# A change to a kernel

A Trainium2 kernel in raw Bass. Each change is traced through the code before it is run; then its result is given, and at the end why.

## The inputs

From the reference program:

~~~python
kernel_name = 'mk_macaron_d1_jaxref_r8_2a159a'
~~~

The reference program's inputs, by name, type and shape:

~~~text
L0_attn_xq: float32 [2, 2048, 128]
L0_attn_time_mix_k: float32 [1, 1, 128]
L0_attn_time_mix_v: float32 [1, 1, 128]
L0_attn_time_mix_r: float32 [1, 1, 128]
L0_attn_time_mix_g: float32 [1, 1, 128]
L0_attn_time_decay: float32 [16]
L0_attn_time_faaaa: float32 [16]
L0_attn_W_r: float32 [128, 128]
L0_attn_W_k: float32 [128, 128]
L0_attn_W_v: float32 [128, 128]
L0_attn_W_g: float32 [128, 128]
L0_attn_W_o: float32 [128, 128]
L0_attn_ln_w: float32 [128]
L0_attn_ln_b: float32 [128]
L0_ffn_ln1_g: float32 [128]
L0_ffn_ln1_b: float32 [128]
L0_ffn_attn_w: float32 [128, 128]
L0_ffn_ln2_g: float32 [128]
L0_ffn_ln2_b: float32 [128]
L0_ffn_gate_w: float32 [8, 128]
L0_ffn_gate_proj: float32 [8, 512, 128]
L0_ffn_up_proj: float32 [8, 512, 128]
L0_ffn_down_proj: float32 [8, 128, 512]
~~~

## The kernel

This version passes the check below. Parts that the changes do not touch are left out, as marked.

~~~python
from contextlib import ExitStack
import concourse.bass as bass
from concourse import mybir
F32 = mybir.dt.float32
I32 = mybir.dt.int32
ALU = mybir.AluOpType
ACT = mybir.ActivationFunctionType
AX = mybir.AxisListType.X
P = 128
C = 128
HALVES = 2
SEQ = 2048
T = SEQ // P
GROUP = 4
G = T // GROUP
E = 8
INTER = 512
CH = INTER // P
TOP = 2
HEADS = 16
HD = C // HEADS
HQ = 32 // HD
EPS = 1e-5
XT = (SEQ * TOP + E * (P - 1)) // P
SLOTS = XT * P
# ... lines 26 to 30 left out
NQ = T // AG
QUADS = C // 32
NA = HALVES * NQ
VQ = HQ * (32 + HD)
# ... lines 35 to 41 stand in the diff
COLS = ("ln1_g", "ln1_b", "ln2_g", "ln2_b", "mix_r", "mix_k", "mix_v", "mix_g", "decay", "ln_w", "ln_b")
# ... lines 43 to 52 stand in the diff
    return rows_ready(*FRONT[n]) <= n - 2
class Chain:
    def __init__(self, eng, sem, base=0):
        self.eng, self.sem, self.base, self.n = eng, sem, base, 0
    def step(self, ins):
        ins.then_inc(self.sem, 1)
        self.n += 1
# ... lines 60 to 76 stand in the diff
    return isinstance(n, int)
def macaron(nc, x_in, consts_in, cols_in, rows_in, bonus_in, weights_in, gate_in, wg_in, wu_in, wd_in, out):
    with ExitStack() as ctx:
        def sb(name, shape, dt=F32):
            return ctx.enter_context(nc.sbuf_tensor(name, shape, dt))
        def sem(name):
            return ctx.enter_context(nc.semaphore(name))
        bank = [ctx.enter_context(nc.psum_tensor(f"bank{i}", [P, 512], F32)) for i in range(8)]
        X = sb("X", [P, HALVES * T, C])
        H = sb("H", [P, HALVES * T, C])
# ... lines 87 to 92 left out
        wg = sb("wg", [P, E * INTER])
        wu = sb("wu", [P, E * INTER])
        wd = sb("wd", [P, E * INTER])
# ... lines 96 to 121 left out
        pick = sb("pick", [P, TOP, T, E])
        both = sb("both", [P, T, E])
        best = sb("best", [P, TOP, T])
        first = sb("first", [P, T])
# ... lines 126 to 128 left out
        share = sb("share", [P, HALVES, TOP, T])
        counts = sb("counts", [P, E, T])
# ... lines 131 to 135 left out
        ends = sb("ends", [P, E])
        start = sb("start", [P, E])
# ... lines 138 to 146 stand in the diff
        mix = slots_io[:].rearrange("p (m i) -> p m i", m=4)
        xsT = sb("xsT", [P, 2, P])
        shared = sb("shared", [P, 2 * HEADS * P])
        sg, hid, hidT, n1T = (shared[:, i * 2 * INTER:(i + 1) * 2 * INTER].rearrange("p (b i) -> p b i", b=2)
                         for i in range(4))
        att = shared[:].rearrange("p (b h i) -> p b h i", b=2, h=HEADS)
        Y = sb("Y", [P, TOP, T, C])
        n2a = sb("n2a", [P, T, C])
        n2 = (n2a[:], Y[:, 1])
        zero = Y[:, 0, 0:SLOTS // FILL // P, :]
# ... lines 157 to 164 left out
        amv = sb("amv", [P, HALVES * T, 2])
        abn = sb("abn", [P, T, 6])
        aroot = sb("aroot", [P, HALVES * T])
        arstd = sb("arstd", [P, HALVES * T])
# ... lines 169 to 179 left out
        add = sb("add", [P, AG, C])
# ... lines 181 to 186 left out
        slot_rows = [nc.dram_tensor(f"slot_rows{h}", (SLOTS, C), F32, kind="Internal").ap() for h in range(HALVES)]
        y_rows = [nc.dram_tensor(f"y_rows{h}", (SLOTS, C), F32, kind="Internal").ap() for h in range(HALVES)]
        s_x = [sem(f"x_loaded{g}") for g in range(HALVES * G)]
        s_small = sem("small_loaded")
        s_big = sem("expert_weights_loaded")
        s_zero = sem("zero_ready")
        s_filled = sem("slots_filled")
        s_dve = sem("vector_step")
        s_pool = sem("gpsimd_step")
        s_var = sem("variances")
        s_root = sem("roots")
        s_n1 = sem("n1_ready")
        s_n1p = sem("n1_transposed")
        s_n1T = sem("n1T_ready")
        s_proj = sem("proj_done")
        s_var2 = sem("variances2")
        s_root2 = sem("roots2")
        s_n2 = sem("n2_ready")
        s_n2p = sem("n2_transposed")
        s_n2T = sem("n2T_ready")
        s_logit = sem("logits_done")
        s_h = sem("h_ready")
        s_cntc = sem("counts_copied")
        s_logc = sem("logits_copied")
# ... lines 211 to 214 left out
        s_table = sem("slots_ready")
        s_scat = [sem(f"rows_scattered{h}") for h in range(HALVES)]
        s_load = [sem(f"slot_rows_loaded{k}") for k in range(4)]
        s_xp = sem("xs_transposed")
        s_xT = sem("xsT_ready")
# ... lines 220 to 225 left out
        s_yc = sem("y_copied")
        s_store = [sem(f"y_stored{k}") for k in range(4)]
# ... lines 228 to 244 left out
        s_kp = sem("k_rows_projected")
# ... lines 246 to 264 left out
        s_z = sem("z_ready")
        s_o = sem("attn_out_done")
# ... lines 267 to 274 stand in the diff
        def _(sp):
            sp.dma_start(consts[:], consts_in).then_inc(s_small, 16)
            sp.dma_start(cols[:], cols_in).then_inc(s_small, 16)
            sp.dma_start(weights[:], weights_in).then_inc(s_small, 16)
            sp.dma_start(gate[:], gate_in).then_inc(s_small, 16)
            sp.dma_start(rows[:], rows_in).then_inc(s_small, 16)
            sp.dma_start(bonus[:], bonus_in).then_inc(s_small, 16)
            for g in range(HALVES * G):
                sp.dma_start(X[:, g * GROUP:(g + 1) * GROUP, :],
                             x_in[g * GROUP * P:(g + 1) * GROUP * P, :].rearrange("(t p) c -> p t c", p=P)
                             ).then_inc(s_x[g], 16)
            sp.wait_ge(s_zero, 1)
            for h in range(HALVES):
                for q in range(FILL):
                    n = SLOTS // FILL
                    sp.dma_start(slot_rows[h][q * n:(q + 1) * n, :].rearrange("(p a) c -> p a c", p=P),
# ... lines 291 to 314 stand in the diff
                    t = half * T + g * GROUP
                    sp.dma_start(out[t * P:(t + GROUP) * P, :].rearrange("(t p) c -> p t c", p=P),
                                 X[:, t:t + GROUP, :]).then_inc(s_out, 16)
            sp.wait_ge(s_out, 16 * HALVES * G)
        @block.gpsimd
        def _(pool):
# ... lines 321 to 323 left out
            def scatter(run):
                layer, half = RUNS[run]
                if layer == 0:
                    pool.wait_ge(s_filled, 16 * FILL * HALVES)
                pool.wait_ge(s_table, run + 1)
                for t in range(T):
                    for k in range(TOP):
                        pool.indirect_dma_start(
                            slot_rows[half], bass.IndirectOffsetOnAxis(slot[:, half, k, t:t + 1], 0),
                            n2[half][:, t, :], None).then_inc(s_scat[half], 16)
# ... lines 334 to 342 stand in the diff
                            Y[:, k, t, :], None, y_rows[half],
                            bass.IndirectOffsetOnAxis(slot[:, half, k, t:t + 1], 0)
                        ).then_inc(s_got[t // GROUP], 16)
            def combine(run, g):
                layer, half = RUNS[run]
                t0 = half * T + g * GROUP
                xg = X[:, t0:t0 + GROUP, :]
                hg = H[:, t0:t0 + GROUP, :]
                pool.wait_ge(s_got[g], 16 * GROUP * TOP * (run + 1))
                link.step(pool.tensor_scalar(hg, hg, 0.5, None, ALU.mult))
                for k in range(TOP):
                    for t in range(g * GROUP, (g + 1) * GROUP):
                        link.step(pool.tensor_scalar(Y[:, k, t, :], Y[:, k, t, :], share[:, half, k, t:t + 1], None,
                                                     ALU.mult))
                link.wait()
                link.step(pool.tensor_tensor(xg, xg, hg, ALU.add))
                link.wait()
                link.step(pool.tensor_tensor(xg, xg, Y[:, 0, g * GROUP:(g + 1) * GROUP, :], ALU.add))
                link.wait()
                pool.tensor_tensor(xg, xg, Y[:, 1, g * GROUP:(g + 1) * GROUP, :], ALU.add).then_inc(s_comb, 1)
# ... lines 363 to 366 left out
            for g in range(G):
                combine(1, g)
# ... lines 369 to 371 left out
            gather(3)
        @block.scalar
# ... lines 374 to 379 stand in the diff
                        h_out(s - 1)
# ... lines 381 to 389 stand in the diff
                act.wait_ge(s_var, m + 1)
                act.activation(root[:, m % 2], var2[:, m % 2], ACT.Sqrt).then_inc(s_root, 1)
            def n1_out(m, src, dst=n1T):
                act.wait_ge(s_n1p, m + 1)
                act.activation(dst[:, m % 2, :], src[:], ACT.Identity,
                               bias=col("ln1_b"), scale=col("ln1_g")).then_inc(s_n1T, 1)
            def h_out(m):
                act.wait_ge(s_n1, m + 1)
                t0 = RUNS[m // G][1] * T + m % G * GROUP
                for t in range(GROUP):
                    ins = act.activation(H[:, t0 + t, :], X[:, t0 + t, :], ACT.Identity,
                                         bias=shift[:, m % 2, t:t + 1], scale=rstd[:, m % 2, 0, t:t + 1])
                ins.then_inc(s_hn, 1)
            def n2_rows(m):
                layer, half = RUNS[m // G]
                s, t0 = m % G, half * T + m % G * GROUP
                if layer and s == 0:
                    act.wait_ge(s_scat[half], 16 * TOP * T * layer)
                    if half:
                        act.wait_ge(s_comb, 2 * G)
                act.wait_ge(s_rstd2, m + 1)
                for t in range(GROUP):
                    ins = act.activation(n2[half][:, s * GROUP + t, :], H[:, t0 + t, :], ACT.Identity,
                                         bias=shift2[:, m % 2, t:t + 1], scale=rstd2[:, m % 2, t:t + 1])
                ins.then_inc(s_n2, 1)
            def roots2(m):
                act.wait_ge(s_var2, m + 1)
                act.activation(root2[:, m % 2], mv2[:, m % 2, :, 1], ACT.Sqrt).then_inc(s_root2, 1)
            def n2_out(m, src):
                act.wait_ge(s_n2p, m + 1)
                act.activation(n2T[:, m % 2, :], src[:], ACT.Identity,
                               bias=col("ln2_b"), scale=col("ln2_g")).then_inc(s_n2T, 1)
# ... lines 422 to 442 stand in the diff
                act.wait_ge(s_tabv, 1)
                act.activation(w_chunk[:], negd_col[:], ACT.Exp, scale=float(P))
                act.activation(w_since[:], const("iota"), ACT.Exp, scale=negd_col[:])
                act.activation(w_until[:], negd_row[:], ACT.Exp, scale=const("left"))
                for h in range(HEADS):
                    ins = act.activation(wm[:, h, :], const("gap"), ACT.Exp, scale=negd_row[:, h * HD:h * HD + 1])
# ... lines 449 to 452 left out
            def attention():
# ... lines 454 to 456 left out
                def step(n, p):
                    q = 1 - p
                    prep = not known(n) or n + 1 < NA
                    close = not known(n) or 1 <= n <= NA
                    front = group_no(FRONT[n]) if known(n) and n in FRONT else None
                    front_end = group_no(FRONT_END[n]) if known(n) and n in FRONT_END else None
                    if close:
# ... lines 464 to 469 left out
                        act.activation(yroot[:], bank[4][:, 0:AT], ACT.Sqrt, bias=const("eps")).then_inc(s_yroot, 1)
# ... lines 471 to 475 left out
                    if prep:
# ... lines 477 to 479 left out
                        else:
                            act.wait_ge(s_XT, n + 1)
                            act.activation(xT[:, q, 0:1], xT[:, p, AT:AT + 1], ACT.Copy,
                                           scale=0.0 if known(n) and n == NQ - 1 else 1.0)
# ... lines 484 to 501 left out
                    if front is not None:
                        n1_out(front, bank[5], n2T)
                    if prep:
                        act.wait_ge(s_rk, n + 2)
                        for l in range(HQ):
                            ins = act.activation(rx[:, q, :, l, :], rT[:], ACT.Copy, scale=const("heads4")[:, l:l + 1])
# ... lines 508 to 511 left out
                        for a in range(AG):
                            act.activation(v_own(q, a),
                                           bank[6][:, a * C:(a + 1) * C].rearrange("p (q l d) -> p q l d", l=HQ, d=HD),
                                           ACT.Copy)
                        act.activation(gT[:, q], bank[6][:, AT:2 * AT], ACT.Silu).then_inc(s_vg, 1)
                    if front is not None:
                        h_out(front)
                    if not known(n) or 0 <= n < NA:
                        act.wait_ge(s_av, n * 2 + 2)
                        act.activation(yT[:], bank[4][:, 0:AT], ACT.Copy, scale=1.0 / HD).then_inc(s_y8, 1)
                    if front is not None:
                        roots2(front)
                attention_steps(act, step)
            act.wait_ge(s_small, 16 * 6)
# ... lines 526 to 535 stand in the diff
                return 16 * ((base + n - 2) // 4)
            return n * 4 + (4 * (base - 2 - rest))
        @block.vector
        def _(dve):
            link = Chain(dve, s_dve)
            def norm_stats(run, s):
                n = run * G + s
                par = n % 2
                t0 = RUNS[run][1] * T + s * GROUP
                if run == 0 or run == 1:
                    dve.wait_ge(s_x[run * G + s], 16)
                link.wait()
                for t in range(GROUP):
                    link.step(dve.bn_stats(bn[:, t, :], X[:, t0 + t, :]))
                link.wait()
                for t in range(GROUP):
                    link.step(dve.bn_aggr(mv[:, par, t, :], bn[:, t, :]))
                link.wait()
                link.step(dve.tensor_scalar(var2[:, par, 0, :], mv[:, par, :, 1], EPS, None, ALU.add))
                dve.tensor_scalar(var2[:, par, 1, :], mv[:, par, :, 1], 1.0 + EPS, EPS * EPS,
                                  ALU.mult, ALU.add).then_inc(s_var, 1)
                link.wait()
            def norm_apply(run, s):
                n = run * G + s
                par = n % 2
                t0 = RUNS[run][1] * T + s * GROUP
                dve.wait_ge(s_root, n + 1)
                if n >= 2:
                    dve.wait_ge(s_hn, n - 1)
                link.step(dve.reciprocal(rstd[:, par], root[:, par]))
                link.wait()
                dve.scalar_tensor_tensor(shift[:, par], mv[:, par, :, 0], -1.0, rstd[:, par, 0, :],
                                         ALU.mult, ALU.mult)
                if n >= 2:
                    dve.wait_ge(s_n1p, n - 1)
                for t in range(GROUP):
                    ins = dve.tensor_scalar(n1[:, par, t, :], X[:, t0 + t, :], mv[:, par, t, 0:1],
                                            rstd[:, par, 1, t:t + 1], ALU.subtract, ALU.mult)
                ins.then_inc(s_n1, 1)
            def add_proj(run, s, src=None):
                n = run * G + s
                par = n % 2
                t0 = RUNS[run][1] * T + s * GROUP
                dve.wait_ge(s_proj, n + 1)
                dve.wait_ge(s_hn, n + 1)
                link.wait()
                hg = H[:, t0:t0 + GROUP, :]
                src = src or bank[2 + par]
                dve.tensor_tensor(hg, hg, src[:].rearrange("p (t c) -> p t c", c=C), ALU.add).then_inc(s_h, 1)
                dve.wait_ge(s_h, n + 1)
                for t in range(GROUP):
                    link.step(dve.bn_stats(bn[:, t, :], H[:, t0 + t, :]))
                link.wait()
                for t in range(GROUP):
                    link.step(dve.bn_aggr(mv2[:, par, t, :], bn[:, t, :]))
                link.wait()
                dve.tensor_scalar(mv2[:, par, :, 1], mv2[:, par, :, 1], EPS, None, ALU.add).then_inc(s_var2, 1)
            def norm2_scale(run, s):
                n = run * G + s
                par = n % 2
                dve.wait_ge(s_root2, n + 1)
                if n >= 2:
                    dve.wait_ge(s_n2, n - 1)
                link.step(dve.reciprocal(rstd2[:, par], root2[:, par]))
                link.wait()
                dve.scalar_tensor_tensor(shift2[:, par], mv2[:, par, :, 0], -1.0, rstd2[:, par],
                                         ALU.mult, ALU.mult).then_inc(s_rstd2, 1)
            def logits(run, s, src=bank[6]):
                n = run * G + s
                dve.wait_ge(s_logit, n + 1)
                dve.tensor_copy(L[:, s * GROUP:(s + 1) * GROUP, :],
                                src[:, 0:GROUP * E].rearrange("p (t e) -> p t e", e=E)).then_inc(s_logc, 1)
# ... lines 608 to 615 left out
            def route_picks(run):
                layer, half = RUNS[run]
                rank = per_expert(const("rank"))
                dve.wait_ge(s_logc, (run + 1) * G)
# ... lines 620 to 637 left out
            def route_counts(run, src):
                dve.wait_ge(s_count, run + 1)
                link.wait()
                dve.tensor_copy(counts[:], src[:, T * E:2 * T * E].rearrange("p (t e) -> p e t", e=E))
                dve.tensor_copy(ahead[:], src[:, 0:T * E].rearrange("p (t e) -> p t e", e=E)).then_inc(s_cntc, 1)
            def route_slots(run):
                layer, half = RUNS[run]
# ... lines 645 to 649 left out
                link.step(dve.tensor_tensor(share[:, half, 1], share[:, half, 0], wexp[:], ALU.mult))
                dve.wait_ge(s_cntc, run + 1)
                ones = ones_et[:].rearrange("p e t -> p (e t)")
                link.step(dve.tensor_tensor_scan(cum[:].rearrange("p e t -> p (e t)"), ones,
                                                 counts[:].rearrange("p e t -> p (e t)"), 0.0, ALU.mult, ALU.add))
                link.wait()
                link.step(dve.tensor_tensor(over[:], cum[:, :, T - 1:T].broadcast_to([P, E, T]),
                                            const("limit").unsqueeze(1).broadcast_to([P, E, T]), ALU.is_gt))
# ... lines 658 to 664 left out
                link.step(dve.tensor_tensor(cum[:], cum[:], counts[:], ALU.subtract))
# ... lines 666 to 668 left out
                link.step(dve.scalar_tensor_tensor(slot_e[:], per_expert(start[:]), float(P), slot_e[:],
                                                   ALU.mult, ALU.add))
                for k in range(TOP):
                    link.wait()
# ... lines 673 to 707 stand in the diff
                    if not known(n) or n >= 2:
                        j = (base + k - 2) % 4
                        dve.wait_ge(s_y, n + (base - 1))
# ... lines 711 to 719 stand in the diff
                dve.wait_ge(s_got[g], 16 * GROUP * TOP * (run + 1))
                xg = X[:, t0:t0 + GROUP, :]
# ... lines 722 to 724 left out
                for k in range(TOP):
                    for t in range(GROUP):
                        ins = dve.scalar_tensor_tensor(
                            X[:, t0 + t, :], Y[:, k, g * GROUP + t, :], share[:, half, k, g * GROUP + t:g * GROUP + t + 1],
# ... lines 729 to 734 left out
            def combined_stats(run, g):
                half = RUNS[run][1]
                dve.wait_ge(s_comb, run * G + g + 1)
                link.wait()
                for t in range(g * GROUP, (g + 1) * GROUP):
                    link.step(dve.bn_stats(abn[:, t, :], X[:, half * T + t, :]))
                link.wait()
                for t in range(g * GROUP, (g + 1) * GROUP):
                    link.step(dve.bn_aggr(amv[:, half * T + t, :], abn[:, t, :]))
# ... lines 744 to 761 left out
            def attention():
                attn_variances(0, T)
# ... lines 764 to 770 stand in the diff
                    for q in range(4):
                        dve.wait_ge(s_sc, n * 8 + (4 * c + q + 1))
# ... lines 773 to 785 left out
                def kv_blocks(n):
# ... lines 787 to 789 left out
                    dve.tensor_tensor(add[:], bank[6][:, 0:AT].rearrange("p (a c) -> p a c", a=AG),
                                      const("block").unsqueeze(1).broadcast_to([P, AG, C]), ALU.mult
# ... lines 792 to 803 left out
                def step(n, p):
# ... lines 805 to 834 left out
                    if prep:
# ... lines 836 to 838 left out
                        if not known(n) or n >= 0:
                            dve.wait_ge(s_kp, n + 1)
# ... lines 841 to 844 left out
                    if not known(n) or 2 <= n < NA + 2:
# ... lines 846 to 848 left out
                        dve.tensor_tensor(xg, xg, bank[7][:, 0:AT].rearrange("p (a c) -> p a c", a=AG),
                                          ALU.add).then_inc(s_xa, 1)
# ... lines 851 to 867 left out
                    if prep:
# ... lines 869 to 871 left out
                        dve.wait_ge(s_kp, n + 2)
# ... lines 873 to 876 left out
                    if front:
                        add_proj(*front, bank[5])
                    if run is not None:
                        route_slots(run)
                def stats(n, run, g):
                    dve.wait_ge(s_xa, rows_ready(run, g))
                    norm_stats(run, g)
                def mean(n, a):
                    return amv[:, bass.ds(n * AG + (AG + a), 1), 0]
                def rs(n, a):
                    return arstd[:, bass.ds(n * AG + (AG + a), 1)]
                attention_steps(dve, step)
            def combine_stats(g):
                combine(0, g)
# ... lines 891 to 893 left out
            link.wait()
            link.step(dve.memset(ones_et[:, :, 0:1], 0.0))
# ... lines 896 to 906 stand in the diff
        def _(pe):
            def fronts():
                for s in range(1, HALVES * G + 4):
                    if 0 <= s - 2 < HALVES * G:
                        m = s - 2
# ... lines 912 to 922 stand in the diff
                            pe.wait_ge(s_logc, m)
                        gate_logits(m, bank[6])
                    if 0 <= s - 3 < HALVES * G:
                        m = s - 3
# ... lines 927 to 932 stand in the diff
                            pe.wait_ge(s_cntc, run)
                        count(run, bank[7])
            def n1_turn(m, dst):
                pe.wait_ge(s_n1, m + 1)
                for t in range(GROUP):
                    mm = pe.transpose(dst[:, t * P:(t + 1) * P], n1[:, m % 2, t, :], ident)
                mm.then_inc(s_n1p, 1)
            def project(m, dst, src=n1T):
                pe.wait_ge(s_n1T, m + 1)
                for t in range(GROUP):
                    mm = pe.matmul(dst[:, t * C:(t + 1) * C], src[:, m % 2, t * P:(t + 1) * P],
                                   weight("proj"), start=True, stop=True)
                mm.then_inc(s_proj, 1)
            def n2_turn(m, dst):
                pe.wait_ge(s_n2, m + 1)
                half, s = RUNS[m // G][1], m % G
                for t in range(GROUP):
                    mm = pe.transpose(dst[:, t * P:(t + 1) * P], n2[half][:, s * GROUP + t, :], ident)
                mm.then_inc(s_n2p, 1)
            def gate_logits(m, dst):
                pe.wait_ge(s_n2T, m + 1)
                for t in range(GROUP):
                    mm = pe.matmul(dst[:, t * E:(t + 1) * E], n2T[:, m % 2, t * P:(t + 1) * P],
                                   gate[:], start=True, stop=True)
                mm.then_inc(s_logit, 1)
            def count(run, dst):
                pe.wait_ge(s_pick, run + 1)
                flat = both[:].rearrange("p t e -> p (t e)")
# ... lines 961 to 992 stand in the diff
                        for c in range(CH):
# ... lines 994 to 1001 stand in the diff
                        for c in range(CH):
# ... lines 1003 to 1011 stand in the diff
                            pe.wait_ge(s_att, n * 8 + (4 * c + q - 3))
                        pe.matmul(bank[q][:], kz[:, p, q, c * P:(c + 1) * P],
                                  rx[:, p, c].rearrange("p l i -> p (l i)"),
                                  start=True, stop=True).then_inc(s_sc, 1)
                def kv(n, p):
                    pe.wait_ge(s_kw, n + 1)
                    pe.wait_ge(s_vg, n + 1)
                    if not known(n) or n + 1 < NA:
# ... lines 1020 to 1039 left out
                def step(n, p):
# ... lines 1041 to 1067 left out
                    if not known(n) or 2 <= n < NA + 2:
# ... lines 1069 to 1071 left out
                        elif n > NA:
                            pe.wait_ge(s_xa, n - 2)
# ... lines 1074 to 1079 left out
                    if front_end is not None:
                        pe.wait_ge(s_h, front_end + 1)
# ... lines 1082 to 1087 left out
                    if prep:
                        pe.wait_ge(s_mix, n + 2)
                        if not known(n) or n >= 2:
                            pe.wait_ge(s_xa, n - 1)
# ... lines 1092 to 1099 left out
                    if known(n) and n in ROUTE:
                        pe.wait_ge(s_logc, (ROUTE[n] + 1) * G)
                        count(ROUTE[n], bank[5])
                    if front is not None:
                        pe.wait_ge(s_logc, front)
                        pe.wait_ge(s_cntc, front // G)
                        n1_turn(front, bank[5])
                    if prep:
# ... lines 1108 to 1119 left out
                        mm.then_inc(s_kp, 1)
                    if front is not None:
                        project(front, bank[5], n2T)
                    if core:
                        chunk_out(n, p, 1)
                attention_steps(pe, step)
# ... lines 1126 to 1135 stand in the diff
    p = np.arange(P)
    def put(name, v):
        a, b = CONST[name]
        c[:, a:b] = v
    put("ident", np.eye(P))
    put("before", p[:, None] < p[None, :])
    put("ones", 1.0)
    put("later", p[None, :] > p[:, None])
    put("gap", np.maximum(p[None, :] - p[:, None] - 1, 0))
    put("iota", p[None, :])
    put("block", p[:, None] // HD == p[None, :] // HD)
    put("centre", np.eye(P) - (p[:, None] // HD == p[None, :] // HD) / HD)
    put("average", (p[:, None] // HD == p[None, :] // HD) / HD)
    put("eps", EPS)
    put("heads4", (p[:, None] // HD) % HQ == np.arange(HQ)[None, :])
# ... lines 1151 to 1157 stand in the diff
    import concourse.bacc as _bacc
    from concourse import mybir as _mybir
    from concourse.bass_utils import run_bass_kernel_spmd as _run
# ... lines 1161 to 1164 left out
    arrays = {
        "x": get("attn_xq").reshape(HALVES * SEQ, C),
# ... lines 1167 to 1174 left out
        "wg": get("ffn_gate_proj").transpose(2, 0, 1).reshape(C, E * INTER),
        "wu": get("ffn_up_proj").transpose(2, 0, 1).reshape(C, E * INTER),
        "wd": get("ffn_down_proj").reshape(E, C, CH, P).transpose(3, 0, 2, 1).reshape(P, E * INTER),
# ... lines 1178 to 1188 left out
~~~

## The check

Each version is built for the chip and then run in the instruction-level simulator with its race detector on. The run must end, and the outputs must be finite and agree with the reference within bounds. A version can fail by a data race, a semaphore race, a deadlock, NaN or inf, wrong values, a read of memory that it has not written, or a refusal by the build. The simulator fills memory that was never written with NaN and refuses most reads of bytes that still belong to an earlier tile. The race detector takes semaphore waits and drains, with what follows from them, as order. Queue order serves between TensorE's matmuls and transposes, except in the row-tile case below; on another engine it does not order a compute instruction's write after an earlier compute instruction's read, whatever the distance. It also counts as data races, when nothing orders them, two engines on one PSUM bank and 32-partition quadrant, reads included; two matmuls from different row tiles of one tiling mode into one bank and quadrant; and two Pool instructions in which different Q7 cores both read or both write the same 16 partitions, the cores being counted from each operand's start partition. A wait on an engine's compute instruction covers its earlier compute instructions. Most reads of SBUF or PSUM bytes last written under another tensor's name are refused, padding included.

## Change 1, to the kernel above

~~~diff
--- before.py
+++ after.py
@@ -35,7 +35,7 @@
 CONST = {}
 _at = 0
 for _name, _width in (("ident", P), ("before", P), ("ones", P), ("later", P), ("gap", P), ("iota", P),
-                      ("block", P), ("centre", P), ("average", P), ("eps", 1), ("heads4", HQ), ("left", 1), ("rank", E), ("limit", T), ("tile", XT + 1)):
+                      ("block", P), ("centre", P), ("average", P), ("eps", 1), ("heads4", HQ), ("left", 1), ("rank", E), ("limit", T), ("tile", XT)):
     CONST[_name] = (_at, _at + _width)
     _at += _width
 NCONST = _at
@@ -43,10 +43,13 @@
 ROWS = ("decay",)
 WEIGHTS = ("proj", "r", "k", "v", "g", "o")
 COMBINE = {6: 0, 8: 1, 10: 2, 12: 3}
-FRONT = {7: (2, 0), 8: (2, 1), 9: (2, 2), 10: (2, 3), 13: (3, 0), 14: (3, 1), 15: (3, 2), NA + 1: (3, 3)}
+FRONT = {7: (2, 0), 8: (2, 1), 9: (2, 2), 10: (2, 3), 13: (3, 0), 14: (3, 1), 15: (3, 2)}
 FRONT_END = {n + 1: front for n, front in FRONT.items()}
-ROUTE = {11: 2, NA + 2: 3}
-LAST = NA + 2
+ROUTE = {11: 2}
+LAST_FRONT = (3, 3)
+PE_PARTS = {0: "n1_turn", 1: "project", 4: "n2_turn", 5: "logits", 7: "count"}
+ACT_PARTS = {0: "n1_out", 2: "roots2", 3: "n2_rows", 4: "n2_out", 7: "top_exp"}
+DVE_PARTS = {1: "add_proj", 2: "scale", 5: "logits", 6: "picks", 7: "counts", 9: "slots"}
 def rows_ready(run, g):
     return run % HALVES * NQ + (g + 1) * GROUP // AG
 def early(n):
@@ -60,17 +63,20 @@
     def wait(self):
         if self.base + self.n:
             self.eng.wait_ge(self.sem, self.base + self.n)
-def steps(eng, first, lo, hi, last, unroll, step):
-    assert (hi - lo) % unroll == 0
-    for n in range(first, lo):
-        step(n, n % unroll)
-    with eng.Fori(0, (hi - lo) // unroll) as i:
-        for k in range(unroll):
-            step(i * unroll + (lo + k), (lo + k) % unroll)
-    for n in range(hi, last + 1):
-        step(n, n % unroll)
+def steps(eng, first, loops, last, unroll, step):
+    n = first
+    for lo, hi in loops:
+        assert (hi - lo) % unroll == 0
+        for m in range(n, lo):
+            step(m, m % unroll)
+        with eng.Fori(0, (hi - lo) // unroll) as i:
+            for k in range(unroll):
+                step(i * unroll + (lo + k), (lo + k) % unroll)
+        n = hi
+    for m in range(n, last + 1):
+        step(m, m % unroll)
 def attention_steps(eng, step):
-    steps(eng, -1, 2, 6, LAST, 2, step)
+    steps(eng, -1, ((2, 6),), NA + 1, 2, step)
 def group_no(group):
     return group[0] * G + group[1]
 def known(n):
@@ -138,9 +144,9 @@
         slot_e = sb("slot_e", [P, T, E])
         slot_f = sb("slot_f", [P, TOP, T])
         slot = sb("slot", [P, HALVES, TOP, T], I32)
-        done_e = sb("done_e", [P, XT + 1, E])
-        tile_ef = sb("tile_ef", [P, XT + 1])
-        tile_e = sb("tile_e", [P, HALVES, XT + 1], I32)
+        done_e = sb("done_e", [P, XT, E])
+        tile_ef = sb("tile_ef", [P, XT])
+        tile_e = sb("tile_e", [P, HALVES * XT], I32)
         slots_io = sb("slots_io", [P, 8 * C])
         xs = slots_io[:, 0:4 * C].rearrange("p (k c) -> p k c", k=4)
         ys = slots_io[:, 4 * C:8 * C].rearrange("p (k c) -> p k c", k=4)
@@ -267,8 +273,9 @@
         s_xa = sem("attn_added")
         block = ctx.enter_context(nc.Block())
         RUNS = [(0, 0), (0, 1), (1, 0), (1, 1)]
-        NXT = XT
-        LO, HI, UN = 3, 35, 4
+        TILES = HALVES * XT
+        UN = 4
+        LO, MID, HI = (3, 11), (XT - 4, XT + 4), TILES - 3
         def v_own(q, a):
             return vz[:, q, a].rearrange("p q (l x) -> p q l x", l=HQ)[:, :, :, 0:HD]
         @block.sync
@@ -291,24 +298,33 @@
                                  zero).then_inc(s_filled, 16)
             for dst, src in ((wg, wg_in), (wu, wu_in), (wd, wd_in)):
                 sp.dma_start(dst[:], src).then_inc(s_big, 16)
-            for run, (layer, half) in enumerate(RUNS):
-                base = run * NXT
-                sp.wait_ge(s_scat[half], 16 * TOP * T * (layer + 1))
-                if run == 2:
-                    sp.wait_ge(s_kp, NA)
+            for layer in range(2):
+                base = layer * TILES
+                def place(n):
+                    half = n // XT if known(n) else second
+                    return half, n * P + (-half * SLOTS)
                 def load(n, k):
                     if not known(n) or base + n >= 4:
                         sp.wait_ge(s_xp, n + (base - 3))
-                    sp.dma_start(xs[:, k, :], slot_rows[half][bass.ds(n * P, P), :]).then_inc(s_load[k], 16)
+                    half, at = place(n)
+                    sp.dma_start(xs[:, k, :], slot_rows[half][bass.ds(at, P), :]).then_inc(s_load[k], 16)
                 def store(n, k):
                     sp.wait_ge(s_yc, n + (base + 1))
-                    sp.dma_start(y_rows[half][bass.ds(n * P, P), :], ys[:, k, :]).then_inc(s_store[k], 16)
+                    half, at = place(n)
+                    sp.dma_start(y_rows[half][bass.ds(at, P), :], ys[:, k, :]).then_inc(s_store[k], 16)
                 def step(n, k):
-                    if not known(n) or n < NXT:
+                    if known(n) and n in (0, XT):
+                        sp.wait_ge(s_scat[n // XT], 16 * TOP * T * (layer + 1))
+                    if known(n) and n == 0 and layer:
+                        sp.wait_ge(s_kp, NA)
+                    if not known(n) or n < TILES:
                         load(n, (base + k) % 4)
                     if not known(n) or n >= 5:
                         store(n - 5, (base + k - 5) % 4)
-                steps(sp, 0, 5, 37, NXT + 4, 4, step)
+                second = 0
+                steps(sp, 0, ((5, XT - 2),), XT + 5, UN, step)
+                second = 1
+                steps(sp, XT + 6, ((XT + 6, TILES - 5),), TILES + 4, UN, step)
             for half in range(HALVES):
                 for g in range(G):
                     sp.wait_ge(s_comb, (2 + half) * G + g + 1)
@@ -334,9 +350,10 @@
             def gather(run):
                 layer, half = RUNS[run]
                 for k in range(4):
-                    pool.wait_ge(s_store[k], 16 * len([n for n in range((run + 1) * NXT) if n % 4 == k]))
+                    pool.wait_ge(s_store[k], 16 * len([n for n in range((run + 1) * XT) if n % 4 == k]))
                 if run:
                     pool.wait_ge(s_comb, run * G)
+                pool.wait_ge(s_scat[1], 16 * TOP * T * (layer + 1))
                 for t in range(T):
                     for k in range(TOP):
                         pool.indirect_dma_start(
@@ -374,6 +391,9 @@
         def _(act):
             def fronts():
                 for s in range(HALVES * G + 4):
+                    if 0 <= s - 3 < HALVES * G:
+                        n2_rows(s - 3)
+                        n2_out(s - 3, bank[4 + (s - 3) % 2])
                     if s < HALVES * G:
                         roots(s)
                     if 0 <= s - 1 < HALVES * G:
@@ -381,9 +401,6 @@
                         n1_out(s - 1, bank[(s - 1) % 2])
                     if 0 <= s - 2 < HALVES * G:
                         roots2(s - 2)
-                    if 0 <= s - 3 < HALVES * G:
-                        n2_rows(s - 3)
-                        n2_out(s - 3, bank[4 + (s - 3) % 2])
                     if s - 3 in (G, 2 * G):
                         top_exp((s - 3) // G - 1)
             def roots(m):
@@ -422,21 +439,36 @@
             def top_exp(run):
                 act.wait_ge(s_gap, run + 1)
                 act.activation(wexp[:], gap2[:], ACT.Exp).then_inc(s_exp, 1)
-            def experts(run):
-                base = run * NXT
+            def last_front(part):
+                m = group_no(LAST_FRONT)
+                if part == "n1_out":
+                    n1_out(m, bank[0])
+                    h_out(m)
+                if part == "roots2":
+                    roots2(m)
+                if part == "n2_rows":
+                    n2_rows(m)
+                if part == "n2_out":
+                    n2_out(m, bank[0])
+                if part == "top_exp":
+                    top_exp(3)
+            def experts(layer):
+                base = layer * TILES
                 def step(n, k):
                     k2 = (base + k) % 2
-                    if not known(n) or n + 1 < NXT:
+                    if not known(n) or n + 1 < TILES:
                         act.wait_ge(s_xp, n + (base + 2))
                         act.activation(xsT[:, 1 - k2, :], bank[0][:, 0:P], ACT.Identity,
                                        bias=col("ln2_b"), scale=col("ln2_g")).then_inc(s_xT, 1)
-                    if not known(n) or 0 <= n < NXT:
+                    if not known(n) or 0 <= n < TILES:
                         act.wait_ge(s_gu, n + (base + 1))
                         act.activation(sg[:, k2, :], bank[1 + k2][:], ACT.Silu).then_inc(s_sg, 1)
-                    if not known(n) or 1 <= n < NXT + 1:
+                    if not known(n) or 1 <= n < TILES + 1:
                         act.wait_ge(s_hp, n + base)
                         act.activation(hidT[:, 1 - k2, :], bank[5 + (1 - k2)][:], ACT.Copy).then_inc(s_hT, 1)
-                steps(act, -1, LO, HI, NXT, UN, step)
+                    if layer and known(n) and n in ACT_PARTS:
+                        last_front(ACT_PARTS[n])
+                steps(act, -1, ((LO[layer], HI),), TILES, UN, step)
             def tables():
                 act.activation(expd_col[:], col("decay"), ACT.Exp)
                 act.activation(expd_row[:], row("decay"), ACT.Exp).then_inc(s_tab, 1)
@@ -526,10 +558,9 @@
             fronts()
             tables()
             experts(0)
+            attention()
+            roots(group_no(LAST_FRONT))
             experts(1)
-            attention()
-            experts(2)
-            experts(3)
         def stored(n, k, base):
             rest = (base + k - 2) % 4
             if known(n):
@@ -673,35 +704,48 @@
                     link.step(dve.tensor_tensor(eq[:], slot_e[:], pick[:, k], ALU.mult))
                     link.wait()
                     link.step(dve.tensor_reduce(slot_f[:, k], eq[:], AX, ALU.add))
-                n = XT + 1
+                n = XT
                 link.step(dve.tensor_tensor(done_e[:], per_expert(ends[:], n),
                                             const("tile").unsqueeze(2).broadcast_to([P, n, E]), ALU.is_le))
                 link.wait()
                 link.step(dve.tensor_reduce(tile_ef[:], done_e[:], AX, ALU.add))
                 link.wait()
-                link.step(dve.tensor_scalar(tile_e[:, half], tile_ef[:], float(E - 1), float(INTER),
+                link.step(dve.tensor_scalar(tile_e[:, half * XT:(half + 1) * XT], tile_ef[:], float(E - 1), float(INTER),
                                             ALU.min, ALU.mult))
                 link.wait()
                 dve.tensor_copy(slot[:, half], slot_f[:]).then_inc(s_table, 1)
             def fronts():
                 for s in range(HALVES * G + 4):
+                    if 0 <= s - 3 < HALVES * G:
+                        norm2_scale((s - 3) // G, (s - 3) % G)
                     if s < HALVES * G:
                         norm_stats(s // G, s % G)
                     if 0 <= s - 1 < HALVES * G:
                         norm_apply((s - 1) // G, (s - 1) % G)
                     if 0 <= s - 2 < HALVES * G:
                         add_proj((s - 2) // G, (s - 2) % G)
-                    if 0 <= s - 3 < HALVES * G:
-                        norm2_scale((s - 3) // G, (s - 3) % G)
                     if 0 <= s - 4 < HALVES * G:
                         logits((s - 4) // G, (s - 4) % G)
                     if s - 3 in (G, 2 * G):
                         route((s - 3) // G - 1)
-            def experts(run, after=None):
-                base = run * NXT
+            def last_front(part):
+                if part == "add_proj":
+                    add_proj(*LAST_FRONT, bank[0])
+                if part == "scale":
+                    norm2_scale(*LAST_FRONT)
+                if part == "logits":
+                    logits(*LAST_FRONT, bank[0])
+                if part == "picks":
+                    route_picks(3)
+                if part == "counts":
+                    route_counts(3, bank[0])
+                if part == "slots":
+                    route_slots(3)
+            def experts(layer, after):
+                base = layer * TILES
                 def step(n, k):
                     k2 = (base + k) % 2
-                    if not known(n) or n < NXT:
+                    if not known(n) or n < TILES:
                         dve.wait_ge(s_sg, n + (base + 1))
                         dve.tensor_tensor(hid[:, k2, :], sg[:, k2, :], bank[3 + k2][:],
                                           ALU.mult).then_inc(s_hid, 1)
@@ -711,9 +755,11 @@
                         if not known(n) or base + n - 2 >= 4:
                             dve.wait_ge(s_store[j], stored(n, k, base))
                         dve.tensor_copy(ys[:, j, :], bank[7][:, 0:C]).then_inc(s_yc, 1)
-                    if after and known(n) and HI <= n < HI + G:
+                    if layer and known(n) and n in DVE_PARTS:
+                        last_front(DVE_PARTS[n])
+                    if known(n) and HI <= n < HI + G:
                         after(n - HI)
-                steps(dve, 0, LO, HI, NXT + 1, UN, step)
+                steps(dve, 0, ((LO[layer], HI),), TILES + 1, UN, step)
             def combine(run, g):
                 layer, half = RUNS[run]
                 t0 = half * T + g * GROUP
@@ -764,7 +810,7 @@
                 link.step(dve.memset(state[:, 0, :], 0.0))
                 attn_rstd(0, 0, T)
                 for k in range(4):
-                    dve.wait_ge(s_store[k], 16 * len([n for n in range(2 * NXT) if n % 4 == k]))
+                    dve.wait_ge(s_store[k], 16 * len([n for n in range(TILES) if n % 4 == k]))
                 def mask(n, c):
                     if not known(n) or n >= 1:
                         dve.wait_ge(s_av, n * 2 + (c - 1))
@@ -896,11 +942,11 @@
             dve.wait_ge(s_small, 16 * 6)
             fronts()
             tables()
-            experts(0)
-            experts(1, after=combine_stats)
+            experts(0, after=combine_stats)
             attention()
-            experts(2)
-            experts(3, after=lambda g: combine(2, g))
+            norm_stats(*LAST_FRONT)
+            norm_apply(*LAST_FRONT)
+            experts(1, after=lambda g: combine(2, g))
             for g in range(G):
                 combine(3, g)
         @block.tensor
@@ -912,11 +958,6 @@
                         if m >= 2:
                             pe.wait_ge(s_h, m - 1)
                         project(m, bank[2 + m % 2])
-                    if 0 <= s - 1 < HALVES * G:
-                        m = s - 1
-                        if m >= 2:
-                            pe.wait_ge(s_n1T, m - 1)
-                        n1_turn(m, bank[m % 2])
                     if 0 <= s - 4 < HALVES * G:
                         m = s - 4
                         if m >= 1:
@@ -927,6 +968,11 @@
                         if m >= 2:
                             pe.wait_ge(s_n2T, m - 1)
                         n2_turn(m, bank[4 + m % 2])
+                    if 0 <= s - 1 < HALVES * G:
+                        m = s - 1
+                        if m >= 2:
+                            pe.wait_ge(s_n1T, m - 1)
+                        n1_turn(m, bank[m % 2])
                     if s - 3 in (G, 2 * G):
                         run = (s - 3) // G - 1
                         if run:
@@ -961,32 +1007,60 @@
                 pe.matmul(dst[:, 0:T * E], const("before"), flat, start=True, stop=True)
                 pe.matmul(dst[:, T * E:2 * T * E], const("ones"), flat, start=True, stop=True
                           ).then_inc(s_count, 1)
-            def experts(run):
-                layer, half = RUNS[run]
-                base = run * NXT
-                pe.wait_ge(s_table, run + 1)
-                if run == 0:
-                    pe.wait_ge(s_big, 16 * 3)
+            def last_front(part):
+                m = group_no(LAST_FRONT)
+                if part == "n1_turn":
+                    n1_turn(m, bank[0])
+                if part == "project":
+                    project(m, bank[0])
+                if part == "n2_turn":
+                    n2_turn(m, bank[0])
+                if part == "logits":
+                    gate_logits(m, bank[0])
+                if part == "count":
+                    count(3, bank[0])
+            def last_front_read(part):
+                m = group_no(LAST_FRONT)
+                if part == "n1_turn":
+                    pe.wait_ge(s_n1T, m + 1)
+                if part == "project":
+                    pe.wait_ge(s_h, m + 1)
+                if part == "n2_turn":
+                    pe.wait_ge(s_n2T, m + 1)
+                if part == "logits":
+                    pe.wait_ge(s_logc, m + 1)
+                if part == "count":
+                    pe.wait_ge(s_cntc, 4)
+            def experts(layer):
+                base = layer * TILES
+                def expert_of(n):
+                    return pe.value_load(tile_e[0:1, bass.ds(n, 1)], min_val=0, max_val=(E - 1) * INTER)
                 def step(n, k):
                     k2 = (base + k) % 2
                     k4 = (base + k + 1) % 4
-                    if not known(n) or n + 1 < NXT:
+                    if known(n) and n in (0, XT):
+                        pe.wait_ge(s_table, layer * HALVES + n // XT + 1)
+                        if n + base == 0:
+                            pe.wait_ge(s_big, 16 * 3)
+                    if not known(n) or n + 1 < TILES:
                         if known(n):
                             pe.wait_ge(s_load[k4], 16 * ((base + n + 1) // 4 + 1))
                         else:
                             pe.wait_ge(s_load[k4], n * 4 + (4 * (base + 1 - k4) + 16))
                         if not known(n) or n + base >= 0:
                             pe.wait_ge(s_xT, n + (base + 1))
+                        if layer and known(n) and n - 1 in PE_PARTS:
+                            last_front_read(PE_PARTS[n - 1])
                         pe.transpose(bank[0][:, 0:P], xs[:, k4, :], ident).then_inc(s_xp, 1)
-                    if not known(n) or 0 <= n < NXT:
-                        at = pe.value_load(tile_e[0:1, half, bass.ds(n, 1)], min_val=0, max_val=(E - 1) * INTER)
+                    if not known(n) or 0 <= n < TILES:
+                        at = expert_of(n)
                         pe.wait_ge(s_xT, n + (base + 1))
                         if not known(n) or base + n >= 2:
                             pe.wait_ge(s_hid, n + (base - 1))
                         pe.matmul(bank[1 + k2][:], xsT[:, k2, :], wg[:, bass.ds(at, INTER)], start=True, stop=True)
                         pe.matmul(bank[3 + k2][:], xsT[:, k2, :], wu[:, bass.ds(at, INTER)], start=True, stop=True
                                   ).then_inc(s_gu, 1)
-                    if not known(n) or 1 <= n < NXT + 1:
+                    if not known(n) or 1 <= n < TILES + 1:
                         pe.wait_ge(s_hid, n + base)
                         if not known(n) or base + n - 1 >= 2:
                             pe.wait_ge(s_hT, n + (base - 2))
@@ -994,8 +1068,8 @@
                             mm = pe.transpose(bank[5 + (1 - k2)][:, c * P:(c + 1) * P],
                                               hid[:, 1 - k2, c * P:(c + 1) * P], ident)
                         mm.then_inc(s_hp, 1)
-                    if not known(n) or 2 <= n < NXT + 2:
-                        at = pe.value_load(tile_e[0:1, half, bass.ds(n - 2, 1)], min_val=0, max_val=(E - 1) * INTER)
+                    if not known(n) or 2 <= n < TILES + 2:
+                        at = expert_of(n - 2)
                         pe.wait_ge(s_hT, n + (base - 1))
                         if not known(n) or base + n - 2 >= 1:
                             pe.wait_ge(s_yc, n + (base - 2))
@@ -1003,9 +1077,12 @@
                             mm = pe.matmul(bank[7][:, 0:C], hidT[:, k2, c * P:(c + 1) * P],
                                            wd[:, bass.ds(at + c * P, C)], start=(c == 0), stop=(c == CH - 1))
                         mm.then_inc(s_y, 1)
-                steps(pe, -1, LO, HI, NXT + 1, UN, step)
+                    if layer and known(n) and n in PE_PARTS:
+                        pe.wait_ge(s_xT, n + (base + 2))
+                        last_front(PE_PARTS[n])
+                steps(pe, -1, ((LO[layer], MID[0]), (MID[1], HI)), TILES + 1, UN, step)
             def attention():
-                pe.wait_ge(s_yc, 2 * NXT)
+                pe.wait_ge(s_yc, TILES)
                 def scores(n, p, c, quads):
                     for q in quads:
                         if not known(n) or c or n >= 1:
@@ -1126,10 +1203,8 @@
             pe.wait_ge(s_small, 16 * 6)
             fronts()
             experts(0)
+            attention()
             experts(1)
-            attention()
-            experts(2)
-            experts(3)
 def _constants():
     import numpy as np
     c = np.zeros((P, NCONST), np.float32)
@@ -1151,7 +1226,7 @@
     put("left", (P - 1 - p)[:, None])
     put("rank", (E - np.arange(E))[None, :])
     put("limit", (P * np.arange(T))[None, :])
-    put("tile", np.arange(XT + 1)[None, :])
+    put("tile", np.arange(XT)[None, :])
     return c
 def kernel(**inputs):
     import numpy as _np
~~~

### Trace

1. Hunks in order.
- Constant "tile" narrows from XT+1 to XT.
- FRONT loses (3,3), ROUTE loses run 3, and LAST_FRONT plus three PARTS tables arrive.
- `steps` takes several loops; attention now ends at NA+1.
- `done_e`, `tile_ef` and `tile_e` narrow; `tile_e` becomes flat [P, 2*XT].
- SP merges both halves of a layer into one pass of TILES tiles.
- `gather` also waits on `s_scat[1]`.
- ACT, DVE and PE `fronts` are reordered.
- ACT, DVE and PE `experts` run per layer and carry group (3,3) on `bank[0]`.
- DVE runs `norm_stats(*LAST_FRONT)` and `norm_apply` after attention, and ACT runs `roots`.

2. Numbers. XT = 5112 // 128 = 39, SLOTS = 4992, TILES = 78. `bank[6][:, AT:2 * AT]` fits 512 columns with AG = 2 (the AG line is left out), so NQ = 8 and NA = 16. LO = (3, 11), MID = (35, 43), HI = 75. PE loops: 3..34 and 43..74 (32 each), or 11..34 (24) in layer 1. ACT and DVE: 72 or 64 trips. All divide by 4.

3. Does SP address the right half inside its loops? The first loop is 5..36: loads 5..36, stores 0..31, half 0. Known steps 37..44 include n = 39, which waits on `s_scat[1]`. The second loop is 45..72: loads start at row 45*128-4992 = 768, and stores start at tile 40, half 1. Known steps 73..82 finish with store 77. Slot numbers `(base + k) % 4` agree with n. Addresses and counts hold.

4. Can SP's wait at n = 39 in layer 1 hang? It needs scatter(3), hence `s_table` 4, written at DVE step 9 ("slots"). DVE step 9 needs only early tiles. The order of Pool's calls is partly left out; gather(2) now needs scatter(3) first. Since `n2[1]` is `Y[:, 1]`, that order is what the aliasing requires. The printed lines show no cycle.

5. `tile_e`: PE reads index n only after `pe.wait_ge(s_table, layer * HALVES + n // XT + 1)` at 0 and 39. DVE writes the half 1 part at step 9, while PE reads indices below 39. The bytes are disjoint.

6. `fronts` reorder. For iteration s, ACT `n2_rows(s-3)` needs DVE `norm2_scale(s-3)`, now first on DVE, which needs `roots2(s-3)` from ACT iteration s-1. PE runs project(s-2), logits(s-4), n2_turn(s-3), n1_turn(s-1). `n1_turn(s-1)` needs `norm_apply(s-1)`, whose root came in iteration s-1. ACT `n1_out(s-1)` follows. No cycle at s = 3, 7 or 11. The `shift2` read of `mv2` precedes link steps that the later `link.wait()` covers.

7. `bank[0]` sharing in layer 1. At step 0, PE waits `s_xT` for n + base + 2, so ACT has read tile 1's transpose; then `n1_turn` writes the whole bank. At step 1, `pe.wait_ge(s_n1T, m + 1)` precedes the next transpose. Project is closed by `s_h` 16 before step 2's transpose, n2_turn by `s_n2T` 16 before step 5's, logits by `s_logc` 16 before step 6's, and count by `s_cntc` 4 before step 8's. Each bank handover has its wait.

8. Dependencies across those steps: h_out at ACT 0, add_proj at DVE 1, roots2 at ACT 2, scale at DVE 2, n2_rows at ACT 3, n2_turn at PE 4, logits at 5, picks at DVE 6, count at PE 7. Every consumer sits at or behind its producer's step, and the producer does not need that consumer. All of them are below LO[1] = 11, so link counts stay outside loops. `n1T` is the fourth part of `shared`, disjoint from `sg`, `hid` and `hidT`, and `project` reads the same default.

9. Does PE overwrite banks 5, 6 or 7 too soon after attention? Step 0 waits `s_n1` 16, which DVE increments after every attention read on its queue, and a wait covers earlier instructions. Banks 4 to 7 are first reused from step 1 onward, after that wait.

10. The front moved out of attention: which waits went with it? The old step 17 reached group (3,3) through `stats`, whose lines are `dve.wait_ge(s_xa, rows_ready(run, g))` and then `norm_stats(run, g)`. rows_ready(3, 3) = 8 + 16 // 2 = 16. The new code after `attention()` calls `norm_stats(*LAST_FRONT)` directly.

11. Does `norm_stats` replace that wait? For run 3 it skips `s_x` and only does `link.wait()` on `s_dve`. It then reads `X[:, 28..31]` with `bn_stats`. Rows 30 and 31 are written by the 16th attention add, at n = 17: `dve.tensor_tensor(xg, xg, bank[7]..., ALU.add).then_inc(s_xa, 1)`. That instruction increments `s_xa`, not the chain.

12. Does a later chain step on DVE cover the add? In step 17 prep is off (n + 1 >= NA). FRONT has no 17, so both `front` and the stats call are absent; COMBINE ends at 12, FRONT_END at 16, ROUTE at 11. Lines 851 to 867 are left out, so a chain step there cannot be excluded, though none of the printed conditions would call for one at n = 17. `attention_steps(dve, step)` ends the function. PE's and SP's waits on `s_xa` or `s_comb` do not hold DVE back before `norm_stats`.

13. Does queue order suffice? The Trainium skill's VectorE page says the drain does not make a same-engine read-after-write safe without a semaphore, and reports stale tails. `add_proj` itself waits on its own `s_h` for this reason. So the read of X rows 30 and 31 is unordered with the add.

14. Remaining: `combine(0, g)` at DVE steps 75..78 waits `s_got`. gather(0) needs 39 tiles stored, which SP reaches by step 43. gather(3) waits `s_comb` 12, met by DVE combine(2). No hang there.

15. Weighing: one candidate stands, the lost `s_xa` 16 wait before `norm_stats(*LAST_FRONT)`, a read after write on VectorE over X. It is present on every schedule unless a left-out line adds a chain step. The forecast is a data race.

Verdict before the run: it fails with a data race (chance of passing: 21 in 100).

### Result

The version failed with a data race.

~~~text
RaceCondition: Single-core race (core 0)
READ(X) without proper synchronization with prior op WRITE(X) which is DVE instruction #1210, but this READ is only synchronized with DVE instructions through #1208.
Prior Instruction I-4570 : DVE TensorTensor wait:S[attn_out_done]>=16 out=[dt.float32@X_set+3840:[[4096, 128], [1, 256]]] in=[dt.float32@X_set+3840:[[4096, 128], [1, 256]], dt.float32@bank7_set:[[512, 128], [1, 256]]] op=AluOpType.add  update:S[attn_added]++1
Current Instruction I-4574 : DVE BNStats out=[dt.float32@bn_set+12:[[24, 128], [1, 6]]] in=[dt.float32@X_set+3840:[[4096, 128], [1, 128]]]  update:S[vector_step]++1
~~~

## Trying a fix

Steps 10 to 13 found it. BNStats I-4574 reads X at +3840, row 30, which I-4570, DVE #1210, wrote with `attn_added` as its only update; the reader is ordered through #1208. A repair can wait for `s_xa` 16 before `norm_stats(*LAST_FRONT)`.

~~~diff
--- before.py
+++ after.py
@@ -945,4 +945,5 @@
             experts(0, after=combine_stats)
             attention()
+            dve.wait_ge(s_xa, rows_ready(*LAST_FRONT))
             norm_stats(*LAST_FRONT)
             norm_apply(*LAST_FRONT)
~~~

`rows_ready(3, 3)` is 16, and the attention adds at n = 2 to 17 raise `s_xa` exactly 16 times, so the wait ends and orders the add before the read. The add needs nothing that comes after the wait, so no cycle arises. What remains is a second fault in layer 1 that the stop hid: the handovers of `bank[0]`, or the left-out order of Pool's calls. The printed waits cover the former, so a pass is likely. Chance of passing: 87 in 100.

The patched version passed the check.

The run confirms the cause: with this one wait the whole check passes, though the patched version was not run on a chip. The patch cures the fault: 16 is the count that the last add itself raises, and the wait stands where `stats` had it, before all four `bn_stats`, though only the two on rows 30 and 31 need that count. This wait was not the only repair possible: any other wait or drain that covers the add before those reads would order them too. It gives up no part of the change. The other moved calls keep their own waits, and `stats` still waits for the remaining groups, so no other printed place needs mending.

## Why change 1 failed

In the check a VectorE read after a VectorE write of the same bytes needs a semaphore wait or a drain that covers the write; the rule comes from the section on the check, and the Trainium skill's VectorE page likewise says that the flush after each op does not make such a read safe. Before the change `stats` supplied that wait for the groups of layer 1; its body is printed, while its calls stand in left-out lines.

Chip harm is unclear: the page also reports that one intervening DVE op removed the stale read in its measured cases, and two `bn_stats` stand between here.

The trace in hindsight. The forecast was right. Steps 10 and 11 decided it: the lost `s_xa` wait with value 16, and a writer outside the chain.

Step 12 left open a chain step in lines 851 to 867; the message settles that against one after the add. Step 13 cites the VectorE page's rule but leaves out its remark on one intervening op, which bears on the chip and not on the check.

Step 4 rested on left-out Pool calls, and step 2 took AG = 2 from the bank width; the message's 256-column add and its wait for 16 agree with AG = 2 and NA = 16. Step 2 is wrong to call 72 and 64 trips: these are the steps in the ACT and DVE loops, which make 18 or 16 trips of four steps each.

To carry over. When a call is moved out of a helper that waited before it, check that a wait or a drain at the new call site still covers the last write of its input. The wait may be on the semaphore which that writer increments, or, where the writer is a compute instruction, on one which a later compute instruction of the writer's engine increments. A chain wait that counts only steps before that writer does not cover it.
